# A change to a kernel

A Trainium2 kernel in raw Bass. Each change is traced through the code before it is run; then its result is given, and at the end why.

## The inputs

From the reference program:

~~~python
kernel_name = 'mk_adaln_ffn_d2_seqx_r4_87d449'
~~~

The reference program's inputs, by name, type and shape:

~~~text
x: float32 [64, 64, 1024]
cond_128: float32 [64, 128]
fside_S_0: float32 [64]
L0_cond_weight: float32 [64, 16, 9]
L0_cond_c_weight: float32 [64, 128]
L0_ffn_weight: float32 [1024, 1024]
L1_cond_W0: float32 [128, 128]
L1_cond_b0: float32 [128]
L1_cond_W1: float32 [128, 128]
L1_cond_b1: float32 [128]
L1_cond_W2: float32 [128, 8]
L1_cond_b2: float32 [8]
L1_cond_weight: float32 [8, 64, 64, 1]
L1_cond_bias_k: float32 [8, 64]
L1_ffn_W: float32 [1024, 1024]
L1_ffn_b: float32 [1024]
L1_ffn_A: float32 [1024, 32]
L1_ffn_Bmat: float32 [32, 1024]
L1_ffn_LiMEs: float32 [8, 32]
~~~

## The kernel

This version passes the check below. Parts that the changes do not touch are left out, as marked.

~~~python
from contextlib import ExitStack
import numpy as np
import concourse.bass as bass
from concourse import mybir
F32 = mybir.dt.float32
F16 = mybir.dt.float16
BF16 = mybir.dt.bfloat16
U32 = mybir.dt.uint32
I32 = mybir.dt.int32
ALU = mybir.AluOpType
ACT = mybir.ActivationFunctionType
AX = mybir.AxisListType
P = 128
B, CH, L = 64, 64, 1024
GRP, CG = 4, 16
TAPS = 9
PH = 8
MB = L // PH
MW = MB + 1
NT = B // 2
NL = L // P
HALF = L // 2
NK, HID = 8, 128
R, E = 32, 8
ZR = R + E
NTOK = B * CH
NANCH = NTOK // 2
NJ = NANCH // P
ZW = 64 + ZR
# ... lines 30 to 33 left out
RING = 6
# ... lines 35 to 38 left out
PACK = {}
# ... lines 40 to 45 left out
def program(nc, x, x_phases, conv_taps, pack, w_rows, w_q, mix_w, w_b, b_ffn, out):
    ctx = ExitStack()
    with ctx:
# ... lines 49 to 52 left out
        def sem(name):
            if name not in sems:
                sems[name] = ctx.enter_context(nc.semaphore(name))
            return sems[name]
        def wait(eng, name, val):
            if val > 0:
                eng.wait_ge(sem(name), val)
# ... lines 60 to 64 left out
        kw = ring_flat[0:NK, 2 * L:6 * L]
# ... lines 66 to 69 left out
        zT = sb("zT", [P, NTOK], F32)
# ... lines 71 to 80 left out
        wsc_b = sb("wsc_b", [P, L], F32)
# ... lines 82 to 85 left out
        ident = sb("ident", [P, P], F32)
        identb = sb("identb", [P, P], BF16)
        ones_f = sb("ones_f", [P, P], F32)
        ones16 = sb("ones16", [P, 1], F16)
# ... lines 90 to 105 left out
        wq_scale = sb("wq_scale", [P, NL], F32)
        wq_inv = sb("wq_inv", [P, NL], F32)
        z_w = sb("z_w", [P, NL, ZW], F16)
        z_col = sb("z_col", [P, 1], F32)
        scal = sb("scal", [P, 1], F32)
        s_max = sb("s_max", [P, 5], F32)
        s_top = sb("s_top", [5, 1], F32)
# ... lines 113 to 135 left out
        gate_w = sb("gate_w", [ZR, 2 * E], F32)
# ... lines 137 to 149 left out
        ps = ctx.enter_context(nc.psum_tensor("ps", [P, 8 * 512], F32))
        def bank(n, k=1):
            return ps[:, n * 512:(n + k) * 512]
        ps_conv, ps_mix, ps_tr, ps_small, ps_dense = bank(0, 2), bank(2, 2), bank(4), bank(5), bank(6, 2)
        ps_trb = ps_tr.bitcast(BF16)
        ps_g = bank(2, 4)
# ... lines 156 to 176 left out
        def _(sp):
            def load_wq(o):
                sp.dma_start(wq_nat[:, o * L:(o + 1) * L], w_q[o * P:(o + 1) * P, :]).then_inc(sem(f"wq_loaded{o}"), 16)
            def load_phases(t):
                wait(sp, "conv_ready", t - 2)
                sp.dma_start(x_ph[:, t % 3, :], x_phases[t]).then_inc(sem(f"ph_loaded{t % 3}"), 16)
# ... lines 183 to 205 stand in the diff
            sp.wait_ge(sem("agg_saved"), 32)
            sp.wait_ge(sem("mixT_zeroed"), 2)
            for h in range(2):
                for e in range(2):
                    sp.dma_start(mixT[e * CH:(e + 1) * CH, :, e * CH + 32 * h:e * CH + 32 * h + 32],
                                 agg_dram[h].rearrange("(t e) i o -> e i t o", e=2)[e]).then_inc(sem("mixT_loaded"), 16)
            sp.wait_ge(sem("agg_b_ready"), 1)
            sp.dma_start(aggb_dram.rearrange("(b o) -> b o", o=CH), agg_b[:, :]).then_inc(sem("agg_b_saved"), 16)
            sp.wait_ge(sem("agg_b_saved"), 16)
            sp.dma_start(zT[64:ZW, :], aggb_dram.rearrange("(a n) -> a n", a=1).to_broadcast([ZR, NTOK])).then_inc(sem("z_bias_loaded"), 16)
            sp.dma_start(mixb_col[:, :], aggb_dram.rearrange("(t p) -> p t", p=P)).then_inc(sem("mixb_col_loaded"), 16)
            def save_x1(t):
                wait(sp, "x1_ready", 2 * t + 2)
                sp.dma_start(x1_dram[t], x1[:, t % 2, :]).then_inc(sem(f"x1_saved{t % 2}"), 16)
# ... lines 220 to 232 left out
            def fetch_x1(n):
                t = ORDER[n]
                if n < 3:
                    sp.wait_ge(sem("conv_ready"), NT)
                elif n < 6:
                    sp.wait_ge(sem("x1_ready"), 2 * NT)
                elif n < NXB:
                    sp.wait_ge(sem("mix_ready"), 2 * NT)
                else:
                    sp.wait_ge(sem(f"xb_moved{n % NXB}"), 32 * (n // NXB))
                sp.wait_ge(sem(f"x1_saved{t % 2}"), 16 * (t // 2 + 1))
                sp.dma_start(xb(n), x1_dram[t]).then_inc(sem(f"xb_moved{n % NXB}"), 16)
            def fetch_x2(n):
                t = ORDER[n]
# ... lines 247 to 260 stand in the diff
                if 0 <= c + 1 - W_SPLIT < NL:
                    load_w(NL + c + 1 - W_SPLIT)
                if c == 2:
                    sp.dma_start(bias_b[:, :], b_ffn.rearrange("(a l) -> a l", a=1).to_broadcast([P, L])).then_inc(sem("bias_loaded"), 16)
# ... lines 265 to 274 left out
        def _(pe):
            mm, tr = nc.tensor.matmul, nc.tensor.transpose
            def wq_transposed(o):
                pe.wait_ge(sem("wq_rounded"), o + 1)
                if o >= 2:
                    pe.wait_ge(sem("wqT_ready"), o - 1)
                q = wst[:, o % 2, 0:HALF].bitcast(BF16).rearrange("p (m e) -> p e m", e=PH)
                for p in range(PH):
# ... lines 283 to 291 stand in the diff
                    pe.wait_ge(sem("agg_ready"), j - 1)
                else:
                    pe.wait_ge(sem("attT_ready"), 1)
                    pe.wait_ge(sem("kw_loaded"), 16)
                for h in range(2):
                    o = 32 * h + 8 * j
                    last = mm(bank(3 + j % 2)[h * B:(h + 1) * B, :], attT[:, :], kw[:, o * CH:(o + 8) * CH], start=True, stop=True)
                last.then_inc(sem("agg_psum"), 1)
            def conv(t):
# ... lines 301 to 303 left out
                for g in range(GRP):
# ... lines 305 to 308 left out
                    last = mm(o, conv_w[:, g, 0:P], xp[:, g, :, 1:MW], start=False, stop=True)
                last.then_inc(sem("conv_ready"), 1)
            def row_total(t):
                wait(pe, "x1sum_ready", t + 1)
                wait(pe, "yinv_ready", min(t + 2, NT))
                mm(ps_small[:, 384:385], ones_f[:, :], x1sum[:, t % 2:t % 2 + 1], start=True, stop=True).then_inc(sem("total_psum"), 1)
            def tokens_out(t):
                wait(pe, "yq_ready", t + 1)
                wait(pe, "yqT_ready", t)
                wait(pe, "z_ready", t - 1)
                for s in range(8):
                    last = tr(ps_trb[:, s * P:(s + 1) * P], yq[:, s, :], identb[:, :])
                last.then_inc(sem("yqT_psum"), 1)
            def mix(t, h):
# ... lines 323 to 326 left out
                for k in range(4):
                    ck = 4 * h + k
                    last = mm(ps_mix[:, ck * P:(ck + 1) * P], x1[:, t % 2, ck * P:(ck + 1) * P], mixT[:, t, :], start=True, stop=True)
                last.then_inc(sem("mix_ready"), 1)
            def int_product(t, h):
                wait(pe, "yqT_ready", t + 1)
                wait(pe, "yb_ready", min(t + 2, NT))
                wait(pe, "f_ready", 2 * t - 1 + h)
                if t == 0:
                    pe.wait_ge(sem("wqT_ready"), 4 * h + 4)
                for p in range(PH):
                    last = mm(acc_bank(h), yqT[:, p, :], wqT[:, p, h * HALF:(h + 1) * HALF], start=p == 0, stop=p == PH - 1)
                last.then_inc(sem("acc_ready"), 1)
            def max_rows(t):
                wait(pe, "rowmax_ready", t + 1)
                wait(pe, "bound_ready", 2 * (t - 2) + 1)
                tr(ps_small[0:8, 0:P], rowmax[:, :], ident[:, :]).then_inc(sem("rowmaxT_ready"), 1)
            def max_back(t):
                wait(pe, "chanmax_ready", t + 1)
                mm(ps_small[:, 128:136], chanmax_rep[:, :, :].rearrange("p a c -> p (a c)"), ident[0:8, 0:8], start=True, stop=True)
                mm(ps_small[:, 144:144 + CG], set_rows[:, :], chanmax[:, :], start=True, stop=True).then_inc(sem("max_psum"), 1)
            def z_bias_sums():
# ... lines 349 to 355 stand in the diff
                wait(pe, "lo_ready", 2 * t + 2)
# ... lines 357 to 363 stand in the diff
                    last = mm(ps_tr[0:ZR, 0:P], z_w[:, k, 0:ZR], x2_cols[:, t % RING, 1, k, :],
                              start=False, stop=k == NL - 1, skip_group_check=True)
                last.then_inc(sem("z_psum"), 1)
            def dense(n, h, lo=0, hi=NL):
                if lo == 0:
# ... lines 369 to 373 left out
                    if n < RING:
                        pe.wait_ge(sem("lo_ready"), 2 * (KEPT + n) + 2)
# ... lines 376 to 379 left out
                for k in range(lo, hi):
                    for i, (a, w) in enumerate(((0, 0), (0, 1), (1, 0))):
                        last = mm(o, x2_cols[:, x2_slot(n), a, k, :], ffn_wT[:, w, k, h * HALF:(h + 1) * HALF],
                                  start=k == 0 and i == 0, stop=k == NL - 1 and i == 2)
                if hi == NL:
                    last.then_inc(sem("dense_ready"), 1)
            pe.wait_ge(sem("pack1_loaded"), 16)
            pe.wait_ge(sem("ident_ready"), 3)
            for g in range(GRP):
                last = mm(ps_small[:, 128 + g * B:128 + (g + 1) * B], pk[:, PACK["w_ctx"]][:, g * P:(g + 1) * P],
                          pk[:, PACK["condT"]], start=True, stop=True)
            last.then_inc(sem("ctx_psum"), 1)
            mm(bank(2)[:, 0:B], pk[:, PACK["mw0"]], pk[:, PACK["condT"]], start=True, stop=True).then_inc(sem("mlp_psum"), 1)
            pe.wait_ge(sem("h_act"), 1)
# ... lines 394 to 446 stand in the diff
                int_product(c - 1, 0)
                max_rows(c)
                int_product(c - 1, 1)
                max_back(c)
                if c == 2:
                    z_bias_sums()
                rank(c - 2)
                if c == W_BOUND:
                    pe.wait_ge(sem("w_acc_ready"), NL)
# ... lines 456 to 511 stand in the diff
                if n < 2:
                    pe.wait_ge(sem("b_parts_ready"), 2)
                    pe.wait_ge(sem("z_exp_ready"), 1)
                wait(pe, "out_ready", 2 * (n - 1))
                for h in range(2):
                    last = mm(delta_bank(n, h), z_parts[:, t * P:(t + 1) * P], b_parts[:, h * HALF:(h + 1) * HALF], start=True, stop=True)
                last.then_inc(sem("delta_ready"), 1)
            dense(4, 1)
            delta(0)
            for n in range(5, 8):
                dense(n, 0)
                delta(2 * n - 9)
                dense(n, 1)
# ... lines 525 to 539 left out
        def _(act):
            A = nc.scalar.activation
            def wq_times(o):
                act.wait_ge(sem("wq_inv_ready"), o + 1)
                if o >= 2:
                    act.wait_ge(sem("wq_rounded"), o - 1)
                A(ring[:, o % 2, :], wq_nat[:, o * L:(o + 1) * L], ACT.Copy, scale=wq_inv[:, o:o + 1]).then_inc(sem("wq_times_act"), 1)
            def wq_out(o):
                act.wait_ge(sem("wqT_psum"), o + 1)
                A(wqT[:, :, o * P:(o + 1) * P], bank(6 + o % 2).bitcast(BF16).rearrange("p (e c) -> p e c", e=PH), ACT.Copy).then_inc(sem("wqT_ready"), 1)
# ... lines 550 to 552 left out
                  bank(3 + j % 2).rearrange("b (o i) -> b o i", o=8), ACT.Copy).then_inc(sem("agg_ready"), 1)
            def row_sums(t):
                wait(act, "x1_ready", 2 * t + 2)
                wait(act, "total_psum", t - 1)
                wait(act, "x1sum_ready", t)
                wait(act, "w_abs_ready", min(t + 2 - W_ABS, NL))
                A(abs_junk[:, :], x1[:, t % 2, :], ACT.Abs, accum_out=x1sum[:, t % 2:t % 2 + 1]).then_inc(sem("x1sum_ready"), 1)
            def tokens_sb(t):
                wait(act, "yqT_psum", t + 1)
                wait(act, "acc_ready", 2 * t)
                A(yqT[:, :, :].rearrange("m p (s c) -> m s p c", s=8),
                  ps_trb.rearrange("m (s p c) -> m s p c", s=8, p=PH), ACT.Copy).then_inc(sem("yqT_ready"), 1)
            def high(t, h):
                wait(act, "mix_ready", 2 * t + 1 + h)
                if h == 0:
                    wait(act, "t_ready", 2 * t + 2)
                    if t >= RING:
                        act.wait_ge(sem("z_psum"), t - RING + 1)
                        act.wait_ge(sem(f"x2_moved{t % RING}"), 16 * (t // RING))
                A(x2_cols[:, t % RING, 0, 4 * h:4 * h + 4, :].rearrange("p c t -> p (c t)"), bank(2 + h),
                  ACT.Copy, scale=t_up[:, t % 4:t % 4 + 1]).then_inc(sem("hi_ready"), 1)
            def scale_rows(t):
                wait(act, "yinv_ready", t + 1)
                wait(act, "yq_ready", t)
                for s in range(8):
                    last = A(yv[:, s, :], yb[:, s, :], ACT.Copy, scale=yinv[:, s:s + 1])
                last.then_inc(sem("yv_ready"), 1)
            def w_abs(k):
                act.wait_ge(sem(f"w_loaded{k % 2}"), 16 * (k // 2 + 1))
                act.wait_ge(sem("x1sum_ready"), k + W_ABS - 1)
                A(abs_junk[:, :], wst[:, k % 2, :], ACT.Abs, accum_out=w_part[:, k:k + 1]).then_inc(sem("w_abs_ready"), 1)
            def w_high(k):
                act.wait_ge(sem("w_scale_ready"), 2)
                act.wait_ge(sem(f"w_loaded{k % 2}"), 16 * ((NL + k) // 2 + 1))
                A(ffn_wT[:, 0, k, :], wst[:, k % 2, :], ACT.Copy, scale=w_up[:, 0:1]).then_inc(sem("w_hi_ready"), 1)
            def token_bias(n):
                if n == 0:
                    act.wait_ge(sem("mixb_col_loaded"), 16)
                    act.wait_ge(sem("wsum_ready"), 1)
# ... lines 592 to 645 stand in the diff
                if 0 <= c - W_ABS < NL:
                    w_abs(c - W_ABS)
                if c == W_BOUND + 1:
                    act.wait_ge(sem("wsum_psum"), 1)
# ... lines 650 to 668 stand in the diff
            act.wait_ge(sem("gateT_psum"), 1)
            for n in range(2):
                A(gateT[n], bank(2 + 2 * n, 2)[0:E, :], ACT.Copy).then_inc(sem("gateT_ready"), 1)
            token_bias(4)
            def z_high(i, k):
                act.wait_ge(sem("z_scaled"), i + 1)
                for n in range(2):
                    A(z_parts[n * R:(n + 1) * R, k * 1024:(k + 1) * 1024], zT[0:R, k * 1024:(k + 1) * 1024], ACT.Copy).then_inc(sem("z_high"), 1)
# ... lines 677 to 703 left out
        def _(pool):
# ... lines 705 to 717 left out
            def wq_times(o):
                pool.wait_ge(sem("wq_inv_ready"), o + 1)
                if o >= 2:
                    pool.wait_ge(sem("wq_rounded"), o - 1)
                g.tensor_scalar(ring[:, o % 2, :], wq_nat[:, o * L:(o + 1) * L], wq_inv[:, o:o + 1], None, ALU.mult).then_inc(sem("wq_times_pool"), 1)
# ... lines 723 to 752 left out
            def w_low(k):
                pool.wait_ge(sem("w_hi_ready"), k + 1)
                src = wst[:, k % 2, :]
                g.tensor_scalar(src, src, w_up[:, 0:1], None, ALU.mult).then_inc(sem("w_scaled"), 1)
                pool.wait_ge(sem("w_scaled"), k + 1)
                g.tensor_tensor(ffn_wT[:, 1, k, :], src, ffn_wT[:, 0, k, :], ALU.subtract).then_inc(sem("w_lo_ready"), 1)
            def add_biases(n):
                if n == 0:
                    pool.wait_ge(sem("bias_loaded"), 16)
                pool.wait_ge(sem(f"xb_moved{n % NXB}"), 32 * (n // NXB) + 16)
                g.tensor_tensor(xb(n), xb(n), bias_b[:, :], ALU.add).then_inc(sem("xb_biased"), 1)
                pool.wait_ge(sem("xb_biased"), n + 1)
# ... lines 765 to 777 stand in the diff
            v = nc.vector
            chain = [0]
            def link(ins):
                chain[0] += 1
                ins.then_inc(sem("vector_chain"), 1)
                dve.wait_ge(sem("vector_chain"), chain[0])
            dve.wait_ge(sem("ident_ready"), 3)
            v.memset(gate_w[:, :], 0.0).then_inc(sem("gate_w_zeroed"), 1)
            dve.wait_ge(sem("gate_w_zeroed"), 1)
            v.tensor_copy(gate_w[R:ZR, 0:E], ident[R:ZR, R:ZR]).then_inc(sem("gate_w_ready"), 1)
            v.tensor_reduce(chan_mask[:, :], ident[:, :].rearrange("p (s c) -> p c s", c=CG), AX.X, ALU.add).then_inc(sem("masks_ready"), 1)
            def wq_maxima(o):
                dve.wait_ge(sem(f"wq_loaded{o}"), 16)
                link(v.tensor_reduce(wq_max[:, o:o + 1], wq_nat[:, o * L:(o + 1) * L], AX.X, ALU.max, apply_absolute_value=True))
                link(v.tensor_scalar(wq_scale[:, o:o + 1], wq_max[:, o:o + 1], 1.0 / QMAX, 1e-30, ALU.mult, ALU.max))
                v.reciprocal(wq_inv[:, o:o + 1], wq_scale[:, o:o + 1]).then_inc(sem("wq_inv_ready"), 1)
            def wq_round(o):
                dve.wait_ge(sem("wq_times_act" if o % 2 == 0 else "wq_times_pool"), o // 2 + 1)
                if o >= 2:
                    dve.wait_ge(sem("wqT_psum"), o - 1)
                v.tensor_scalar(wst[:, o % 2, 0:HALF].bitcast(BF16), ring[:, o % 2, :], MAGIC, -MAGIC, ALU.add, ALU.add).then_inc(sem("wq_rounded"), 1)
            def channel_bias():
                dve.wait_ge(sem("ctx_psum"), 1)
                v.tensor_tensor(ybias[:, :, :].rearrange("p b g -> p g b"), ps_small[:, 128:128 + GRP * B].rearrange("p (g b) -> p g b", g=GRP),
                                pk[:, PACK["fside"]].unsqueeze(2).to_broadcast([P, GRP, B]), ALU.add).then_inc(sem("ybias_ready"), 1)
                dve.wait_ge(sem("ybias_ready"), 1)
# ... lines 804 to 808 left out
            def attention():
                dve.wait_ge(sem("att_exp_ready"), 1)
                link(v.tensor_reduce(att_s[:, 1:2], att_e[:, :], AX.X, ALU.add))
                link(v.reciprocal(att_s[:, 2:3], att_s[:, 1:2]))
                v.tensor_scalar(att[:, :], att_e[:, :], att_s[:, 2:3], None, ALU.mult).then_inc(sem("att_ready"), 1)
# ... lines 814 to 818 left out
                    v.tensor_reduce(s_max[0:E if n == 2 else P, n:n + 1], src, AX.X, ALU.max, apply_absolute_value=True).then_inc(sem("s_max_ready"), 1)
            def small_scales():
                dve.wait_ge(sem("s_top_psum"), 2)
                v.tensor_scalar(scal[:, 0:1], ps_small[:, 304:305], 1.0, None, ALU.mult).then_inc(sem("scal_ready"), 1)
                link(v.tensor_scalar(s_exp[:, :], ps_small[:, 300:304], 1e-20, None, ALU.max))
                link(v.tensor_scalar(s_exp[:, :].bitcast(U32), s_exp[:, :].bitcast(U32), EXPMASK, None, ALU.bitwise_and))
                v.tensor_scalar(s_up[:, :].bitcast(I32), s_exp[:, :].bitcast(I32), -1.0, float((254 + TOP) << 23), ALU.mult, ALU.add).then_inc(sem("s_scale_ready"), 1)
                v.tensor_scalar(s_down[:, :].bitcast(I32), s_exp[:, :].bitcast(I32), float(-(TOP << 23)), None, ALU.add).then_inc(sem("s_scale_ready"), 1)
                dve.wait_ge(sem("scal_ready"), 1)
                dve.wait_ge(sem("s_scale_ready"), 2)
            def rank_weights():
                dve.wait_ge(sem("rank_hi_ready"), 2)
                v.scalar_tensor_tensor(z_w[:, :, 64:64 + R], pk[:, PACK["a"]].rearrange("p (k r) -> p k r", k=NL), s_up[:, 1:2],
                                       z_w[:, :, 0:R], ALU.mult, ALU.subtract)
                v.scalar_tensor_tensor(z_w[:, :, 64 + R:64 + ZR], pk[:, PACK["w8"]].rearrange("p (k r) -> p k r", k=NL), s_up[:, 0:1],
                                       z_w[:, :, R:ZR], ALU.mult, ALU.subtract).then_inc(sem("z_w_ready"), 1)
            def delta_weights():
# ... lines 836 to 847 stand in the diff
                v.tensor_tensor(yb[:, :, :].rearrange("p (b g) m -> p b g m", b=2), ps_conv.rearrange("p (g b m) -> p b g m", g=GRP, b=2),
                                ybias[:, 2 * t:2 * t + 2, :].unsqueeze(3).to_broadcast([P, 2, GRP, MB]), ALU.add).then_inc(sem("yb_ready"), 1)
            def row_max(t):
                wait(dve, "yb_ready", t + 1)
                wait(dve, "rowmaxT_ready", t)
                v.tensor_reduce(rowmax[:, :], yb[:, :, :], AX.X, ALU.max, apply_absolute_value=True).then_inc(sem("rowmax_ready"), 1)
            def chan_max(t):
                wait(dve, "rowmaxT_ready", t + 1)
                wait(dve, "max_psum", t)
                v.tensor_reduce(chanmax[:, :], ps_small[0:8, 0:P].rearrange("p (a c) -> p c a", a=PH), AX.X, ALU.max).then_inc(sem("chanmax_half"), 1)
                wait(dve, "chanmax_half", t + 1)
                v.tensor_copy(chanmax_rep[:, :, :], chanmax[:, :].unsqueeze(1).to_broadcast([8, PH, CG])).then_inc(sem("chanmax_ready"), 1)
# ... lines 860 to 867 left out
                v.reciprocal(yinv[:, :], yscale[:, :]).then_inc(sem("yinv_ready"), 1)
# ... lines 869 to 876 left out
                    dve.wait_ge(sem("wsc_ready"), 1)
# ... lines 878 to 881 left out
            def tile_scale(t):
                wait(dve, "total_psum", t + 1)
                v.tensor_scalar(bound[:, 0:1], ps_small[:, 384:385], scal[:, 0:1], 1e-20, ALU.mult, ALU.max).then_inc(sem("bound_ready"), 1)
# ... lines 885 to 887 left out
                v.tensor_scalar(t_up[:, t % 4:t % 4 + 1].bitcast(I32), bound[:, 1:2].bitcast(I32), -1.0, float((254 + TOP) << 23), ALU.mult, ALU.add).then_inc(sem("t_ready"), 1)
                v.tensor_scalar(t_down[:, t:t + 1].bitcast(I32), bound[:, 1:2].bitcast(I32), float(-(TOP << 23)), None, ALU.add).then_inc(sem("t_ready"), 1)
            def low(t, h):
                wait(dve, "hi_ready", 2 * t + h + 1)
                v.scalar_tensor_tensor(x2_cols[:, t % RING, 1, 4 * h:4 * h + 4, :].rearrange("p k t -> p (k t)"), bank(2 + h),
                                       t_up[:, t % 4:t % 4 + 1], x2_cols[:, t % RING, 0, 4 * h:4 * h + 4, :].rearrange("p k t -> p (k t)"),
                                       ALU.mult, ALU.subtract).then_inc(sem("lo_ready"), 1)
# ... lines 895 to 900 stand in the diff
                wait(dve, "z_lo_ready", t + 1)
                v.scalar_tensor_tensor(zT[0:ZR, cols], ps_tr[0:ZR, 0:P], t_down[0:ZR, t:t + 1],
                                       z_lo[:, :], ALU.mult, ALU.add).then_inc(sem("z_ready"), 1)
            def fold(n, h):
                dve.wait_ge(sem("dense_ready"), 2 * n + h + 1)
                dve.wait_ge(sem("xb_fixed"), n + 1)
                t = ORDER[n]
# ... lines 908 to 944 stand in the diff
            for c in range(2, NT):
                if c >= 3:
                    rank_out(c - 3)
                rounded(c - 1)
                if c == 2:
                    dve.wait_ge(sem("s_top_psum"), 1)
                    v.tensor_reduce(s_top[:, :], ps_small[0:5, 160:288], AX.X, ALU.max).then_inc(sem("s_top_ready"), 1)
                conv_bias(c)
                if c == 2:
                    small_scales()
                if c == W_BOUND:
                    dve.wait_ge(sem("w_top_psum"), 1)
                    v.tensor_reduce(w_top[:, :], ps_small[0:1, 160:288], AX.X, ALU.max).then_inc(sem("w_top_ready"), 1)
                tile_scale(c - 2)
                if c == W_BOUND:
                    dve.wait_ge(sem("w_top_psum"), 2)
                    link(v.tensor_scalar(w_exp[:, :], ps_small[:, 300:301], 1e-20, None, ALU.max))
                    link(v.tensor_scalar(w_exp[:, :].bitcast(U32), w_exp[:, :].bitcast(U32), EXPMASK, None, ALU.bitwise_and))
                    v.tensor_scalar(w_up[:, :].bitcast(I32), w_exp[:, :].bitcast(I32), -1.0, float((254 + TOP) << 23), ALU.mult, ALU.add).then_inc(sem("w_scale_ready"), 1)
                    v.tensor_scalar(w_down[:, :].bitcast(I32), w_exp[:, :].bitcast(I32), float(-(TOP << 23)), None, ALU.add).then_inc(sem("w_scale_ready"), 1)
                row_max(c)
# ... lines 966 to 968 left out
                chan_max(c)
                low(c - 2, 1)
# ... lines 971 to 979 stand in the diff
                    v.tensor_reduce(w_max[:, :], w_part[:, :], AX.X, ALU.max).then_inc(sem("w_max_ready"), 1)
            rank_out(NT - 3)
# ... lines 982 to 991 left out
            link(v.tensor_scalar(unscale[:, :], t_down[:, :], w_down[:, 0:1], None, ALU.mult))
            low(NT - 1, 0)
            low(NT - 1, 1)
# ... lines 995 to 1001 stand in the diff
            flat = lambda a: a.rearrange("p j e -> p (j e)")
            link(v.tensor_scalar(h_log, logits[:, :, 0, :], s_down[:, 0:1], None, ALU.mult))
            v.tensor_scalar(d_log, logits[:, :, 1, :], s_down[:, 1:2], None, ALU.mult).then_inc(sem("logits_read"), 1)
            dve.wait_ge(sem("bias_loaded"), 16)
            link(v.tensor_tensor(h_log, h_log, bias_b[:, 0:E].unsqueeze(1).to_broadcast([P, NJ, E]), ALU.add))
            v.tensor_reduce(gmx[:, 0:1], h_log, AX.XY, ALU.max, apply_absolute_value=True).then_inc(sem("gmax_ready"), 1)
            dve.wait_ge(sem("logits_read"), 1)
# ... lines 1009 to 1015 stand in the diff
            link(v.tensor_scalar(flat(h_log), flat(h_log), gmx[:, 6:7], 0.5, ALU.mult, ALU.mult))
            link(v.tensor_scalar(flat(d_log), flat(d_log), gmx[:, 7:8], 0.5, ALU.mult, ALU.mult))
            link(v.tensor_tensor(lg, h_log, d_log, ALU.add))
            link(v.tensor_reduce(gsm[:, 0, :], lg, AX.X, ALU.max))
            v.tensor_tensor(lg, lg, gsm[:, 0, :].unsqueeze(2).to_broadcast([P, NJ, E]), ALU.subtract).then_inc(sem("gate_in_ready"), 1)
            dve.wait_ge(sem("gate_exp_ready"), 1)
            link(v.tensor_reduce(gsm[:, 1, :], ex, AX.X, ALU.add))
            link(v.reciprocal(gsm[:, 2, :], gsm[:, 1, :]))
            link(v.tensor_tensor(pr, ex, gsm[:, 2, :].unsqueeze(2).to_broadcast([P, NJ, E]), ALU.mult))
            for j in range(NJ):
                last = v.max(top8[:, j, :], pr[:, j, :])
            link(last)
            v.tensor_tensor(mk, pr, top8[:, :, 1:2].to_broadcast([P, NJ, E]), ALU.subtract).then_inc(sem("gate_in_ready"), 1)
            dve.wait_ge(sem("gate_exp_ready"), 2)
            link(v.tensor_scalar(flat(mk), flat(mk), 1.0, None, ALU.add))
            link(v.reciprocal(flat(mk), flat(mk)))
            link(v.tensor_tensor(wt, pr, mk, ALU.mult))
            link(v.tensor_reduce(gsm[:, 3, :], wt, AX.X, ALU.add))
# ... lines 1034 to 1039 stand in the diff
                dve.wait_ge(sem("pmix_psum"), i + 1)
                zk = zT[0:R, k * 1024:(k + 1) * 1024].rearrange("p (a e) -> p a e", e=2)
                link(v.tensor_tensor(zk, zk, ps_g[0:R, k * 512:(k + 1) * 512].unsqueeze(2).to_broadcast([R, 512, 2]), ALU.mult))
                v.tensor_reduce(z_max[:, 8 * k:8 * k + 8], zT[0:R, k * 1024:(k + 1) * 1024].rearrange("p (t c) -> p t c", c=P),
# ... lines 1044 to 1048 left out
            fold(3, 0)
            dve.wait_ge(sem("z_top_psum"), 1)
            v.tensor_reduce(z_top[:, :], ps_small[0:NT, 0:R], AX.X, ALU.max).then_inc(sem("z_top_ready"), 1)
# ... lines 1052 to 1151 left out
~~~

## The check

Each version is built for the chip and then run in the instruction-level simulator with its race detector on. The run must end, and the outputs must be finite and agree with the reference within bounds. A version can fail by a data race, a semaphore race, a deadlock, NaN or inf, wrong values, a read of memory that it has not written, or a refusal by the build. The simulator fills memory that was never written with NaN and refuses most reads of bytes that still belong to an earlier tile. The race detector takes semaphore waits and drains, with what follows from them, as order. Queue order serves between TensorE's matmuls and transposes, except in the row-tile case below; on another engine it does not order a compute instruction's write after an earlier compute instruction's read, whatever the distance. It also counts as data races, when nothing orders them, two engines on one PSUM bank and 32-partition quadrant, reads included; two matmuls from different row tiles of one tiling mode into one bank and quadrant; and two Pool instructions in which different Q7 cores both read or both write the same 16 partitions, the cores being counted from each operand's start partition. A wait on an engine's compute instruction covers its earlier compute instructions. Most reads of SBUF or PSUM bytes last written under another tensor's name are refused, padding included.

## Change 1, to the kernel above

~~~diff
--- before.py
+++ after.py
@@ -183,23 +183,23 @@
             def load_x(t):
                 wait(sp, "x1_ready", 2 * (t - 2))
                 sp.dma_start(x_in[:, t % 3, :], x_t[t]).then_inc(sem(f"x_loaded{t % 3}"), 16)
+            load_wq(0)
             sp.dma_start(pk[:, 0:PACK_1], pack[:, 0:PACK_1]).then_inc(sem("pack1_loaded"), 16)
-            load_wq(0)
+            load_wq(1)
             load_phases(0)
             sp.dma_start(conv_w[:, :, :], conv_taps).then_inc(sem("conv_w_loaded"), 16)
-            load_wq(1)
             load_wq(2)
+            sp.dma_start(kw, mix_w.rearrange("k o i a -> k (o i a)")).then_inc(sem("kw_loaded"), 16)
             load_wq(3)
-            sp.dma_start(kw, mix_w.rearrange("k o i a -> k (o i a)")).then_inc(sem("kw_loaded"), 16)
             sp.dma_start(pk[:, PACK_1:PACK_W], pack[:, PACK_1:PACK_W]).then_inc(sem("pack2_loaded"), 16)
+            load_wq(4)
             load_phases(1)
-            load_wq(4)
             load_wq(5)
-            load_wq(6)
-            load_x(0)
-            load_wq(7)
             sp.dma_start(b_flat[:, :], w_b.rearrange("r (a l) -> (r a) l", a=4)).then_inc(sem("flat_loaded"), 16)
             sp.dma_start(kw_flat[:, :], mix_w.rearrange("k o i a -> (k o i a)").rearrange("(p n) -> p n", p=P)).then_inc(sem("flat_loaded"), 16)
+            load_wq(6)
+            load_wq(7)
+            load_x(0)
             load_phases(2)
             load_x(1)
             sp.dma_start(b_rank, w_b).then_inc(sem("b_loaded"), 16)
@@ -247,14 +247,16 @@
                 sp.wait_ge(sem("dense_ready"), 2 * (n - RING) + 2)
                 sp.wait_ge(sem(f"x2_moved{t % RING}"), 16 * (t // RING + 1))
                 sp.dma_start(ring[:, x2_slot(n), :], x2_dram[t]).then_inc(sem(f"x2_moved{x2_slot(n)}"), 16)
+            load_phases(3)
+            load_x(2)
             for c in range(1, NT + 2):
                 if c >= 2:
                     save_x1(c - 2)
                 if c >= 3 and c - 3 < KEPT:
                     save_x2(c - 3)
-                if 3 <= c + 2 < NT:
+                if 4 <= c + 2 < NT:
                     load_phases(c + 2)
-                if 2 <= c + 1 < NT:
+                if 3 <= c + 1 < NT:
                     load_x(c + 1)
                 if 0 <= c + 1 - W_ABS < NL:
                     load_w(c + 1 - W_ABS)
@@ -283,9 +285,11 @@
                     last = tr(bank(6 + o % 2).bitcast(BF16)[:, p * P:(p + 1) * P], q[:, p, :], identb[:, :])
                 last.then_inc(sem("wqT_psum"), 1)
             def wq_scales_out():
-                pe.wait_ge(sem("wqT_ready"), NL)
+                pe.wait_ge(sem("wq_inv_ready"), NL)
+                pe.wait_ge(sem("agg_ready"), 4)
+                pe.wait_ge(sem("agg_b_ready"), 1)
                 for o in range(NL):
-                    last = mm(ps_dense[:, o * P:(o + 1) * P], wq_scale[:, o:o + 1].to_broadcast([P, P]), ident[:, :], start=True, stop=True)
+                    last = mm(ps_mix[:, o * P:(o + 1) * P], wq_scale[:, o:o + 1].to_broadcast([P, P]), ident[:, :], start=True, stop=True)
                 last.then_inc(sem("wsc_psum"), 1)
             def agg_weights(j):
                 if j >= 2:
@@ -349,7 +353,7 @@
                 pe.wait_ge(sem("z_w_ready"), 1)
                 for n, c in ((0, 0), (1, 64)):
                     for k in range(NL):
-                        last = mm(ps_tr[64:ZW, 400:401], z_w[:, k, c:c + ZR], ones16[:, 0:1],
+                        last = mm(bank(6)[64:ZW, 0:1], z_w[:, k, c:c + ZR], ones16[:, 0:1],
                                   start=n == 0 and k == 0, stop=n == 1 and k == NL - 1)
                 last.then_inc(sem("z_col_psum"), 1)
             def rank(t):
@@ -357,7 +361,7 @@
                 wait(pe, "z_ready", t)
                 wait(pe, "yqT_ready", min(t + 2, NT))
                 if t == 0:
-                    pe.wait_ge(sem("z_col_ready"), 1)
+                    pe.wait_ge(sem("z_w_ready"), 1)
                 for k in range(NL):
                     mm(ps_tr[0:ZW, 0:P], z_w[:, k, :], x2_cols[:, t % RING, 0, k, :], start=k == 0, stop=False, skip_group_check=True)
                 for k in range(NL):
@@ -394,53 +398,55 @@
             mm(bank(2)[:, 64:64 + B], pk[:, PACK["mw1"]], h0[:, :], start=True, stop=True).then_inc(sem("mlp_psum"), 1)
             pe.wait_ge(sem("h_act"), 2)
             mm(bank(2)[0:B, 128:128 + NK], h1[:, :], pk[:, PACK["mw2"]], start=True, stop=True).then_inc(sem("mlp_psum"), 1)
+            wq_transposed(0)
             pe.wait_ge(sem("conv_w_loaded"), 16)
             conv(0)
-            wq_transposed(0)
             pe.wait_ge(sem("att_ready"), 1)
             tr(bank(2)[0:NK, 192:192 + B], att[:, :], ident[0:B, 0:B]).then_inc(sem("mlp_psum"), 1)
             wq_transposed(1)
-            max_rows(0)
             agg_weights(0)
             agg_weights(1)
             pe.wait_ge(sem("pack2_loaded"), 16)
             mm(bank(2)[0:B, 256:256 + CH], attT[:, :], pk[0:NK, PACK["mixb"]], start=True, stop=True).then_inc(sem("agg_b_psum"), 1)
             tr(bank(2)[0:R, 384:384 + E], pk[0:E, PACK["limes"]], ident[0:E, 0:E]).then_inc(sem("limesT_psum"), 1)
             wq_transposed(2)
-            max_back(0)
             agg_weights(2)
             agg_weights(3)
+            max_rows(0)
             wq_transposed(3)
-            for c in range(1, NT):
-                if c < NT:
-                    conv(c)
-                if c >= 2:
-                    row_total(c - 2)
+            max_back(0)
+            wq_transposed(4)
+            conv(1)
+            wq_transposed(5)
+            pe.wait_ge(sem("agg_ready"), 4)
+            tokens_out(0)
+            wq_transposed(6)
+            int_product(0, 0)
+            wq_scales_out()
+            wq_transposed(7)
+            max_rows(1)
+            int_product(0, 1)
+            max_back(1)
+            pe.wait_ge(sem("s_max_ready"), 5)
+            pe.wait_ge(sem("yinv_ready"), 2)
+            tr(ps_small[0:5, 160:288], s_max[:, :], ident[:, :]).then_inc(sem("s_top_psum"), 1)
+            for c in range(2, NT):
+                conv(c)
                 if c == 2:
-                    pe.wait_ge(sem("s_max_ready"), 5)
-                    tr(ps_small[0:5, 160:288], s_max[:, :], ident[:, :]).then_inc(sem("s_top_psum"), 1)
+                    pe.wait_ge(sem("s_top_ready"), 1)
+                    mm(ps_small[:, 300:305], s_top[:, 0:1].to_broadcast([5, P]), ident[0:5, 0:5], start=True, stop=True).then_inc(sem("s_top_psum"), 1)
+                if c == 2:
+                    tokens_out(c - 1)
+                    pe.wait_ge(sem("s_scale_ready"), 1)
+                row_total(c - 2)
                 if c == W_BOUND:
                     pe.wait_ge(sem("w_max_ready"), 1)
                     tr(ps_small[0:1, 160:288], w_max[:, :], ident[:, :]).then_inc(sem("w_top_psum"), 1)
-                if c == 1:
-                    pe.wait_ge(sem("agg_ready"), 4)
-                tokens_out(c - 1)
-                if c == 1:
-                    wq_transposed(4)
-                    wq_transposed(5)
-                    int_product(0, 0)
-                    wq_transposed(6)
-                    max_rows(1)
-                    wq_transposed(7)
-                    int_product(0, 1)
-                    wq_scales_out()
-                    max_back(1)
-                    continue
-                if c == 2:
-                    pe.wait_ge(sem("s_top_ready"), 1)
-                    mm(ps_small[:, 300:305], s_top[:, 0:1].to_broadcast([5, P]), ident[0:5, 0:5], start=True, stop=True).then_inc(sem("s_top_psum"), 1)
+                if c > 2:
+                    tokens_out(c - 1)
                 if c == W_BOUND:
                     pe.wait_ge(sem("bound_ready"), 2 * (c - 2) + 1)
+                    pe.wait_ge(sem("w_top_ready"), 1)
                     mm(ps_small[:, 300:301], w_top[:, 0:1].to_broadcast([1, P]), ident[0:1, 0:1], start=True, stop=True).then_inc(sem("w_top_psum"), 1)
                 mix(c - 2, 0)
                 mix(c - 2, 1)
@@ -456,56 +462,62 @@
                     for h in range(2):
                         last = mm(bank(6 + h), ones_f[:, :], wsum_b[:, h * HALF:(h + 1) * HALF], start=True, stop=True)
                     last.then_inc(sem("wsum_psum"), 1)
+            dense(0, 0, 0, 5)
             row_total(NT - 2)
             tokens_out(NT - 1)
             mix(NT - 2, 0)
             mix(NT - 2, 1)
+            dense(0, 0, 5, 8)
             int_product(NT - 1, 0)
             int_product(NT - 1, 1)
-            dense(0, 0)
             rank(NT - 2)
-            dense(0, 1)
+            dense(0, 1, 0, 4)
             row_total(NT - 1)
             mix(NT - 1, 0)
             mix(NT - 1, 1)
-            dense(1, 0)
-            rank(NT - 1)
-            dense(1, 1, 0, 4)
-            pe.wait_ge(sem("z_ready"), NT)
+            dense(0, 1, 4, 8)
+            dense(1, 0, 0, 2)
+            anchors = zT.rearrange("p (j a e) -> p j a e", a=P, e=2)
+            def logits_out(js):
+                for j in js:
+                    last = mm(ps_g[:, j * 2 * E:(j + 1) * 2 * E], anchors[0:ZR, j, :, 1], gate_w[:, :], start=True, stop=True)
+                return last
+            pe.wait_ge(sem("z_ready"), NT - 2)
+            pe.wait_ge(sem("lo_ready"), 2 * NT)
             pe.wait_ge(sem("gate_w_ready"), 1)
             pe.wait_ge(sem("limesT_ready"), 1)
-            anchors = zT.rearrange("p (j a e) -> p j a e", a=P, e=2)
-            for j in range(NJ):
-                last = mm(ps_g[:, j * 2 * E:(j + 1) * 2 * E], anchors[0:ZR, j, :, 1], gate_w[:, :], start=True, stop=True)
-            last.then_inc(sem("logits_psum"), 1)
-            dense(1, 1, 4, 8)
-            dense(2, 0, 0, 1)
+            logits_out(range(NJ - 1))
+            rank(NT - 1)
+            dense(1, 0, 2, 5)
+            pe.wait_ge(sem("z_ready"), NT)
+            logits_out(range(NJ - 1, NJ)).then_inc(sem("logits_psum"), 1)
+            dense(1, 0, 5, 8)
             pe.wait_ge(sem("gmax_ready"), 2)
             tr(ps_small[0:2, 0:P], gmx[:, 0:2], ident[:, :]).then_inc(sem("g_top_psum"), 1)
-            dense(2, 0, 1, 3)
+            dense(1, 1, 0, 2)
             pe.wait_ge(sem("g_top_ready"), 1)
             mm(ps_small[:, 128:130], g_top[:, 0:1].to_broadcast([2, P]), ident[0:2, 0:2], start=True, stop=True).then_inc(sem("g_top_psum"), 1)
-            dense(2, 0, 3, 8)
+            dense(1, 1, 2, 8)
+            dense(2, 0)
             dense(2, 1)
-            dense(3, 0, 0, 2)
             pe.wait_ge(sem("gate_ready"), 1)
             for j in range(NJ):
                 last = tr(ps_g[0:E, j * P:(j + 1) * P], gate[:, 7, j, :], ident[:, :])
             last.then_inc(sem("gateT_psum"), 1)
-            dense(3, 0, 2, 5)
+            dense(3, 0, 0, 5)
             for k in (3, 0, 1, 2):
                 pe.wait_ge(sem("gateT_ready"), 2)
                 mm(ps_g[0:R, k * 512:(k + 1) * 512], limes_n[:, :], gateT[k // 2][:, (k % 2) * 512:(k % 2 + 1) * 512],
                    start=True, stop=True).then_inc(sem("pmix_psum"), 1)
             dense(3, 0, 5, 8)
             dense(3, 1)
-            dense(4, 0, 0, 2)
+            dense(4, 0, 0, 3)
             pe.wait_ge(sem("z_max_ready"), 4)
             tr(ps_small[0:NT, 0:R], z_max[:, :], ident[0:R, 0:R]).then_inc(sem("z_top_psum"), 1)
-            dense(4, 0, 2, 4)
+            dense(4, 0, 3, 5)
             pe.wait_ge(sem("z_top_ready"), 1)
             mm(ps_small[:, 128:128 + NT], z_top[:, 0:1].to_broadcast([NT, P]), ident[0:NT, 0:NT], start=True, stop=True).then_inc(sem("z_top_psum"), 1)
-            dense(4, 0, 4, 8)
+            dense(4, 0, 5, 8)
             def delta(n):
                 t = ORDER[n]
                 pe.wait_ge(sem("z_parts_ready"), (t // 8 + 1) % 4 + 1)
@@ -592,54 +604,64 @@
                 wait(act, "xb_fixed", n)
                 t = ORDER[n]
                 A(row_bias[:, :], wsum_b[:, :], ACT.Copy, scale=mixb_col[:, t:t + 1]).then_inc(sem("row_bias_ready"), 1)
+            def z_bias(k):
+                if k == 0:
+                    act.wait_ge(sem("z_bias_loaded"), 16)
+                    act.wait_ge(sem("z_col_ready"), 1)
+                cols = zT[64:ZW, k * 1024:(k + 1) * 1024]
+                A(cols, cols, ACT.Copy, scale=z_col[64:ZW, :]).then_inc(sem("z_bias_ready"), 1)
             mb01 = pk[:, PACK["mb01"]]
+            wq_times(0)
             act.wait_ge(sem("mlp_psum"), 1)
             A(h0[:, :], bank(2)[:, 0:B], ACT.Gelu, bias=mb01[:, 0:1]).then_inc(sem("h_act"), 1)
             act.wait_ge(sem("mlp_psum"), 2)
             A(h1[:, :], bank(2)[:, 64:64 + B], ACT.Gelu, bias=mb01[:, 1:2]).then_inc(sem("h_act"), 1)
-            wq_times(0)
             act.wait_ge(sem("att_logits_ready"), 2)
             A(att_e[:, :], att[:, :], ACT.Exp, bias=att_s[:, 0:1]).then_inc(sem("att_exp_ready"), 1)
             wq_out(0)
+            wq_times(2)
             act.wait_ge(sem("mlp_psum"), 4)
             A(attT[:, :], bank(2)[0:NK, 192:192 + B], ACT.Copy).then_inc(sem("attT_ready"), 1)
-            wq_times(2)
             wq_out(1)
             agg_out(0)
             agg_out(1)
             act.wait_ge(sem("limesT_psum"), 1)
             act.wait_ge(sem("gate_w_zeroed"), 1)
             A(gate_w[0:R, E:2 * E], bank(2)[0:R, 384:384 + E], ACT.Copy).then_inc(sem("limesT_ready"), 1)
-            scale_rows(0)
             wq_out(2)
-            wq_times(4)
             agg_out(2)
             agg_out(3)
             act.wait_ge(sem("agg_ready"), 4)
             for h in range(2):
                 act.dma_start(agg_dram[h], agg[h * B:(h + 1) * B]).then_inc(sem("agg_saved"), 16)
+            wq_times(4)
+            scale_rows(0)
             wq_out(3)
-            for c in range(1, NT):
-                if c >= 2:
-                    row_sums(c - 2)
+            wq_out(4)
+            wq_times(6)
+            wq_out(5)
+            tokens_sb(0)
+            wq_out(6)
+            act.wait_ge(sem("wsc_psum"), 1)
+            A(wsc_b[:, :], ps_mix, ACT.Copy).then_inc(sem("wsc_ready"), 1)
+            wq_out(7)
+            scale_rows(1)
+            for c in range(2, NT):
+                row_sums(c - 2)
                 tokens_sb(c - 1)
-                if c == 1:
-                    wq_out(4)
-                    wq_times(6)
-                    wq_out(5)
-                    wq_out(6)
-                    wq_out(7)
-                    act.wait_ge(sem("wsc_psum"), 1)
-                    A(wsc_b[:, :], ps_dense, ACT.Copy).then_inc(sem("wsc_ready"), 1)
                 if c == 2:
                     act.wait_ge(sem("s_scale_ready"), 2)
                     act.wait_ge(sem("z_w_zeroed"), 1)
                     A(z_w[:, :, 0:R], pk[:, PACK["a"]].rearrange("p (k r) -> p k r", k=NL), ACT.Copy, scale=s_up[:, 1:2]).then_inc(sem("rank_hi_ready"), 1)
                     A(z_w[:, :, R:ZR], pk[:, PACK["w8"]].rearrange("p (k r) -> p k r", k=NL), ACT.Copy, scale=s_up[:, 0:1]).then_inc(sem("rank_hi_ready"), 1)
-                if c >= 2:
-                    high(c - 2, 0)
-                    high(c - 2, 1)
-                if c == 3:
+                high(c - 2, 0)
+                high(c - 2, 1)
+                if c == 2:
+                    act.wait_ge(sem("z_col_psum"), 1)
+                    A(z_col[64:ZW, :], bank(6)[64:ZW, 0:1], ACT.Copy).then_inc(sem("z_col_ready"), 1)
+                if c < 6:
+                    z_bias(c - 2)
+                if c == 7:
                     act.wait_ge(sem("b_loaded"), 16)
                     for n in (0, 2):
                         A(b_parts[n * R:(n + 1) * R, :], b_rank, ACT.Copy, scale=s_up[0:R, 3:4]).then_inc(sem("rank_hi_ready"), 1)
@@ -650,19 +672,20 @@
                     A(wsum_b[:, :], ps_dense, ACT.Copy).then_inc(sem("wsum_ready"), 1)
                 if 0 <= c - W_SPLIT < NL:
                     w_high(c - W_SPLIT)
+                if c == NT - 1:
+                    token_bias(0)
                 scale_rows(c)
             row_sums(NT - 2)
             tokens_sb(NT - 1)
             high(NT - 2, 0)
             high(NT - 2, 1)
-            token_bias(0)
+            token_bias(1)
             row_sums(NT - 1)
             high(NT - 1, 0)
             high(NT - 1, 1)
-            token_bias(1)
+            token_bias(2)
             act.wait_ge(sem("gate_in_ready"), 1)
             A(gate[:, 3], gate[:, 2], ACT.Exp).then_inc(sem("gate_exp_ready"), 1)
-            token_bias(2)
             act.wait_ge(sem("gate_in_ready"), 2)
             A(gate[:, 5], gate[:, 5], ACT.Exp, scale=-2.0).then_inc(sem("gate_exp_ready"), 1)
             token_bias(3)
@@ -765,13 +788,18 @@
                 pool.wait_ge(sem("row_bias_ready"), n + 1)
                 g.tensor_tensor(xb(n), xb(n), row_bias[:, :], ALU.add).then_inc(sem("xb_fixed"), 1)
             for c in range(1, NT + 1):
+                if c == NT:
+                    add_biases(0)
                 add_layer0(c - 1, 0)
                 add_layer0(c - 1, 1)
                 if 0 <= c - W_ABS < NL:
                     w_acc(c - W_ABS)
                 if 0 <= c - W_SPLIT < NL:
                     w_low(c - W_SPLIT)
-            for n in range(NT):
+            add_biases(1)
+            add_biases(2)
+            pool.wait_ge(sem("gate_ready"), 1)
+            for n in range(3, NT):
                 add_biases(n)
         @block.vector
         def _(dve):
@@ -836,12 +864,6 @@
                 dve.wait_ge(sem("rank_hi_ready"), 4)
                 v.scalar_tensor_tensor(b_parts[R:2 * R, :], b_rank, s_up[0:R, 3:4], b_parts[0:R, :], ALU.mult, ALU.subtract).then_inc(sem("b_parts_ready"), 1)
                 v.tensor_scalar(limes_n[:, :], pk[0:E, PACK["limes"]], s_up[0:E, 2:3], 2.0 ** -(TOP + 1), ALU.mult, ALU.mult).then_inc(sem("b_parts_ready"), 1)
-            def z_bias():
-                dve.wait_ge(sem("z_col_psum"), 1)
-                link(v.tensor_copy(z_col[64:ZW, :], ps_tr[64:ZW, 400:401]))
-                dve.wait_ge(sem("z_bias_loaded"), 16)
-                v.tensor_scalar(zT[64:ZW, :], zT[64:ZW, :], z_col[64:ZW, :], None, ALU.mult).then_inc(sem("z_col_ready"), 1)
-                dve.wait_ge(sem("z_col_ready"), 1)
             def conv_bias(t):
                 wait(dve, "conv_ready", t + 1)
                 wait(dve, "yv_ready", t)
@@ -895,6 +917,7 @@
             def rank_out(t):
                 wait(dve, "z_psum", t + 1)
                 wait(dve, "t_ready", 2 * t + 2)
+                wait(dve, "z_bias_ready", t // 8 + 1)
                 cols = slice(t * P, (t + 1) * P)
                 v.scalar_tensor_tensor(z_lo[:, :], ps_tr[64:ZW, 0:P], t_down[64:ZW, t:t + 1], zT[64:ZW, cols],
                                        ALU.mult, ALU.add).then_inc(sem("z_lo_ready"), 1)
@@ -908,37 +931,37 @@
                 buf = xb(n)[:, h * HALF:(h + 1) * HALF]
                 v.scalar_tensor_tensor(buf, dense_bank(n, h), unscale[:, t:t + 1], buf, ALU.mult, ALU.add).then_inc(sem("folded"), 1)
             wq_maxima(0)
+            channel_bias()
+            wq_maxima(1)
             attention_logits()
-            wq_maxima(1)
-            channel_bias()
             wq_round(0)
+            attention()
+            wq_maxima(2)
+            wq_round(1)
             conv_bias(0)
-            attention()
             row_max(0)
-            wq_round(1)
-            wq_maxima(2)
-            chan_max(0)
             wq_maxima(3)
             wq_round(2)
+            chan_max(0)
+            wq_maxima(4)
+            wq_round(3)
             dve.wait_ge(sem("masks_ready"), 1)
             scales(0)
+            wq_maxima(5)
+            wq_round(4)
             dve.wait_ge(sem("agg_b_psum"), 1)
             dve.wait_ge(sem("limesT_ready"), 1)
             v.tensor_copy(agg_b[:, :], bank(2)[0:B, 256:256 + CH]).then_inc(sem("agg_b_ready"), 1)
-            wq_maxima(4)
-            wq_round(3)
+            wq_maxima(6)
             rounded(0)
-            conv_bias(1)
-            wq_maxima(5)
-            wq_round(4)
-            row_max(1)
-            wq_maxima(6)
             wq_round(5)
             wq_maxima(7)
             wq_round(6)
-            chan_max(1)
+            conv_bias(1)
+            row_max(1)
             wq_round(7)
             small_maxima()
+            chan_max(1)
             scales(1)
             layer0(0, 0)
             layer0(0, 1)
@@ -971,9 +994,7 @@
                 layer0(c - 1, 0)
                 scales(c)
                 layer0(c - 1, 1)
-                if c == 2:
-                    z_bias()
-                if c == 4:
+                if c == 8:
                     delta_weights()
                 if c == W_BOUND - 1:
                     dve.wait_ge(sem("w_abs_ready"), NL)
@@ -995,7 +1016,6 @@
             fold(0, 0)
             fold(0, 1)
             rank_out(NT - 1)
-            fold(1, 0)
             dve.wait_ge(sem("logits_psum"), 1)
             logits = ps_g[:, 0:NJ * 2 * E].rearrange("p (j w e) -> p j w e", w=2, e=E)
             h_log, d_log, lg, ex, pr, mk, wt, gt = (gate[:, n] for n in range(8))
@@ -1009,7 +1029,7 @@
             v.tensor_reduce(gmx[:, 1:2], d_log, AX.XY, ALU.max, apply_absolute_value=True).then_inc(sem("gmax_ready"), 1)
             dve.wait_ge(sem("g_top_psum"), 1)
             v.tensor_reduce(g_top[:, :], ps_small[0:2, 0:P], AX.X, ALU.max).then_inc(sem("g_top_ready"), 1)
-            fold(1, 1)
+            fold(1, 0)
             dve.wait_ge(sem("g_top_psum"), 2)
             link(v.tensor_scalar(gmx[:, 4:6], ps_small[:, 128:130], 1e-6, None, ALU.max))
             link(v.reciprocal(gmx[:, 6:8], gmx[:, 4:6]))
@@ -1034,6 +1054,7 @@
             link(v.tensor_scalar(gsm[:, 4, :], gsm[:, 3, :], 1e-9, None, ALU.add))
             link(v.reciprocal(gsm[:, 5, :], gsm[:, 4, :]))
             v.tensor_tensor(gt, wt, gsm[:, 5, :].unsqueeze(2).to_broadcast([P, NJ, E]), ALU.mult).then_inc(sem("gate_ready"), 1)
+            fold(1, 1)
             fold(2, 0)
             fold(2, 1)
             def z_mixed(i, k):
~~~

### Trace

1. Hunks in order.
 - SP start: reorders load_wq, pack, kw, b_flat/kw_flat and load_x.
 - SP loop: load_phases(3) and load_x(2) hoisted in front of the loop.
 - wq_scales_out: banks 6-7 become ps_mix (banks 2-3), with new waits.
 - z_bias_sums: output goes to bank 6, partitions 64-103.
 - rank(0): waits z_w_ready.
 - PE prologue, c=1 and c=2 rewritten; tail reordered, logits split 15+1.
 - ACT: reordered; z_bias moves here in four pieces; b_parts at c=7; token_bias earlier.
 - Pool: add_biases(0) at c==NT, gate_ready wait before n=3.
 - DVE: z_bias removed, rank_out waits z_bias_ready, delta_weights at c=8, prologue and folds reordered.

2. SP. Each load_wq has its own semaphore. kw fills ring slots 2..5 on partitions 0-7, while wq_times writes slots 0 and 1. The moved DMAs carry no wait that could block. load_phases(3) and load_x(2) once, then c=2 gives load_phases(4) and load_x(3): no tile is skipped or repeated.

3. Can the prologue deadlock?
 - wq_transposed(0) needs wq_rounded 1. DVE reaches wq_round(0) after attention_logits, fed by the third mlp matmul, already issued. ACT wq_times(0) needs only wq_maxima(0).
 - ACT wq_times(2) needs wq_inv_ready 3. DVE wq_maxima(2) follows attention(), whose att_exp_ready is earlier on ACT.
 - chan_max(0) needs max_rows(0), which follows agg_weights(3), hence agg_ready 2; ACT gives it after wq_out(1).
 - PE wq_transposed(2) needs wq_round(2), in front of chan_max(0).
 - wq_transposed(3) needs wq_round(3), after chan_max(0), whose transpose is already issued.
 - ACT wq_times(4) needs inv 5, from wq_maxima(4) after chan_max(0).
 - scale_rows(0) needs scales(0), fed by max_back(0), in front of wq_transposed(4).
 - wq_transposed(6) needs wq_rounded 7; wq_round(6) needs wq_times_act 4, which ACT issues after wq_out(4).
 - int_product(0, 0) needs yb_ready 2; conv_bias(1) follows wq_round(6), and conv(1) is issued earlier.
 
 No cycle in the printed order.

4. wq_scales_out overwrites banks 2-3. Last readers of the old contents: ACT's limesT copy, DVE's agg_b copy, ACT's agg_out. `pe.wait_ge(sem("agg_ready"), 4)` covers bank 3. `agg_b_ready` covers bank 2, since the agg_b copy waits limesT_ready. wq_scale is linked ahead of each reciprocal, so wq_inv_ready 8 covers it. ACT copies ps_mix between wq_out(6) and wq_out(7), while PE transposes into bank 7. The next writer, mix(0,0), has its waits left out. The printed part of layer0 waits wsc_ready; if x1 follows layer0, a mix that waits for x1 inherits that order.

5. ps_small at c=2. The s_top transpose follows `yinv_ready` 2, after scales(1) has read bank 5. The broadcast matmul follows s_top_ready. row_total(0) then writes bank 5; `pe.wait_ge(sem("s_scale_ready"), 1)` covers the two earlier DVE reads of 300:305, since the wait on a DVE instruction covers its predecessors. DVE runs small_scales before tile_scale(0), in agreement. At W_BOUND the new w_top_ready wait only adds order.

6. z_col. Bank 6 was last read by wq_out, and int_product(0, 1) waits wqT_ready 8. z_bias_sums writes bank 6 at partitions 64-103, one accumulation group with one start. ACT alone reads it, after z_col_psum. The next writer of bank 6 is wsum, behind w_acc_ready 8; that needs w_abs(5), later on ACT than the z_col copy.

7. z_bias on ACT: c=2..5 gives k=0..3, columns 0..4095. The in-place Copy takes a pointer scale from z_col[64:104], all at partition 64. rank_out(t) waits t//8+1: t=0 gives 1, t=8 gives 2, t=31 gives 4. Does ACT's z_col_psum wait at c=2 block its own producer? PE needs yqT_ready 2, earlier on ACT, mix inputs from Pool and SP, which need only earlier ACT work, and chan_max(2), which needs low(0,0) at most. It terminates.

8. b_parts moves from c=3 to c=7, delta_weights from c=4 to c=8. rank_hi_ready reaches 4 on ACT at c=7, so the DVE wait is met. Is b_rank overwritten meanwhile? Its definition is left out. A place in the ring on partitions 0-31 would already meet kw or wq_times, so the ring is unlikely; another alias cannot be read here.

9. Pool: add_biases(0) stands in front of add_layer0(31). It waits xb_moved0 at 16, from fetch_x1(0), which waits conv_ready 32 and x1_saved for ORDER[0]. dense shows lo_ready 2*(KEPT+n)+2 for the first six, so ORDER[0] is a kept tile. Could SP stand at save_x1(31), which waits x1_ready 64, before fetching? That would be a cycle with Pool. The lines placing fetch_x1 (265 to 274) are left out. The separate conv_ready condition for n<3 fits an early fetch but does not prove one. This stays an open risk.

10. Token biases. token_bias(0) runs on ACT at c=31 after wsum_ready. token_bias(n) waits xb_fixed n before rewriting row_bias, so the single buffer is safe. Pool waits gate_ready only before n=3; the folds in front of gate_ready are 0,0, 0,1 and 1,0, needing xb_fixed 2 at most. fold(1,1) comes after gate_ready, and xb_fixed 3 for fold(2) is independent of it. ACT token_bias(3) needs xb_fixed 3, and token_bias(4) needs add_biases(3), after gate_ready. No cycle.

11. Split logits. j=0..14 reads tokens 0..3839, tiles 0..29, matched by `z_ready` NT-2 = 30. j=15 reads tiles 30 and 31 after z_ready 32. The outputs are columns 0..255 of bank 2 alone; `lo_ready` 64 covers the last reads of banks 2-3, ACT's high included since low waits hi_ready. A later start clears bits, not data, as the Trainium skill's PSUM page states, and each group is one matmul, so earlier columns survive. rank(31) writes bank 4 and rank_out(31) reads it before z_ready 32.

12. Dense tail. dense(0, 0, 0, 5) needs lo_ready 54, met by low(26,1) inside the loop. Partial k ranges cover 0-5-8, 0-4-8 and 0-2-5-8. dense(2,1) may need fold(1,1), which follows gate_ready and needs no later PE work. fold(1,0) has dense(1,0) complete before the gmax transpose. dense(4,0) may need fold(3,0), which stands before DVE's z_top_psum wait. Bank waits inside dense are left out.

13. Weighing. No printed line yields a race or an unwritten read. The main doubt is a hang if fetch_x1(0) is placed behind save_x1(31); next, an alias of b_rank. The riskiest visible new access, the wsc matmuls over banks 2-3, is closed by `pe.wait_ge(sem("agg_b_ready"), 1)` with agg_ready 4. The forecast is a pass.

Verdict before the run: it passes the check (chance of passing: 70 in 100).

### Result

The version passed the check. It also gave the right result on a Trainium2 chip.

## Why change 1 passed

A near version failed with a data race:

~~~text
PsumBankConflict: PSUM bank conflict (core 0): DVE READ(ps) and the earlier PE WRITE(ps) both use PSUM bank 5, partitions 0-31, and nothing orders them: the earlier instruction is PE instruction #147 and engine DVE is only synchronized with PE instructions through #146.
Prior Instruction I-733 :  PE Matmult wait:S[yinv_ready]>=2 out=[dt.float32@ps_set+2944:[[4096, 128], [1, 1]]] in=[dt.float32@x1sum_set:[[2, 128], [1, 1]], dt.float32@ones_f_set:[[128, 128], [1, 128]]] start_tensor_calc=True stop_tensor_calc=True tile_size=(128, 128) tile_position=(0, 0)  update:S[total_psum]++1
[cut]
~~~

From that version to this one:

~~~diff
--- before.py
+++ after.py
@@ -436,9 +436,13 @@
                     pe.wait_ge(sem("s_top_ready"), 1)
                     mm(ps_small[:, 300:305], s_top[:, 0:1].to_broadcast([5, P]), ident[0:5, 0:5], start=True, stop=True).then_inc(sem("s_top_psum"), 1)
+                if c == 2:
+                    tokens_out(c - 1)
+                    pe.wait_ge(sem("s_scale_ready"), 1)
                 row_total(c - 2)
                 if c == W_BOUND:
                     pe.wait_ge(sem("w_max_ready"), 1)
                     tr(ps_small[0:1, 160:288], w_max[:, :], ident[:, :]).then_inc(sem("w_top_psum"), 1)
-                tokens_out(c - 1)
+                if c > 2:
+                    tokens_out(c - 1)
                 if c == W_BOUND:
                     pe.wait_ge(sem("bound_ready"), 2 * (c - 2) + 1)
@@ -656,6 +660,6 @@
                     act.wait_ge(sem("z_col_psum"), 1)
                     A(z_col[64:ZW, :], bank(6)[64:ZW, 0:1], ACT.Copy).then_inc(sem("z_col_ready"), 1)
-                if 3 <= c < 7:
-                    z_bias(c - 3)
+                if c < 6:
+                    z_bias(c - 2)
                 if c == 7:
                     act.wait_ge(sem("b_loaded"), 16)
~~~

The easiest place to break was PSUM bank 5, partitions 0-31, at `c == 2`. `small_scales` on DVE reads `ps_small` columns 304 and 300:304, released by `s_top_psum` 2. The next PE writer of bank 5 is `row_total(0)`, at column 384. Different columns do not help: the message and the Trainium skill's PSUM page both count a conflict by bank and quadrant.

The near version ran `row_total(0)` straight after the broadcast matmul. The message names PE #147, whose `x1sum` input, `total_psum` update and `yinv_ready` wait at 2 identify `row_total(0)`; DVE was synchronized only through #146, likely that broadcast. The DVE read is likely one of the two in `small_scales`, as the printed message does not name it.

This version puts `pe.wait_ge(sem("s_scale_ready"), 1)` in front of `row_total(0)`. The `s_up` instruction makes that increment after both reads, and a wait on an engine's compute instruction covers its earlier compute instructions. `tokens_out(1)` now stands before the wait and writes bank 4.

The kernel before the change issued `row_total(0)` ahead of the `s_top` transpose, so DVE's `s_top_psum` waits already covered it. The next printed bank 5 writer after the broadcast, `max_rows(2)`, waits for `rowmax_ready` 3, which follows `small_scales` on DVE.

The trace in hindsight. The forecast was right. Step 5 decided it: it saw that `row_total(0)` writes bank 5 after the broadcast and closed it with the `s_scale_ready` wait. Step 13 ranked the `wsc` matmuls as riskier, while the near run shows bank 5 as the place that broke. No conclusion that the verdict rests on is demonstrably false. Step 2 says that the moved DMAs carry no wait that could block: the hoisted `load_phases(3)` waits for `conv_ready` 1, which is harmless because `conv(0)` needs nothing that SP issues later. Steps 8, 9 and 12 rested partly on left-out lines: the place of `b_rank`, the place of `fetch_x1`, and `KEPT`, taken as 26 for the 54. Step 4 inferred mix's order from left-out waits, and step 7 inferred what `chan_max(2)` needs. The simulator pass settles that no hang follows from `fetch_x1` and that no race or wrong value from a `b_rank` alias showed up.

To carry over. When a matmul is moved to follow another that writes the same PSUM bank, check for every reader of the earlier result in that bank and quadrant, even at other columns, that the matmul waits for the reader or that the reader waits for the matmul or a later one; a wait on the last reader's increment, or on a later compute instruction of that engine, closes it.
